# A change to a kernel

A Trainium2 kernel in Tile for eight cores. Each change is traced through the code before it is run; then its result is given, and at the end why.

## The inputs

From the reference program:

~~~python
kernel_name = 'mk_decoder_postln_d1_seqx_r8_bb0b5a'
~~~

The reference program's inputs, by name, type and shape, before any split over the cores:

~~~text
x: bfloat16 [16, 128, 128]
ctx_1024: bfloat16 [16, 128, 128]
L0_attn_Wq: bfloat16 [128, 128]
L0_attn_bq: bfloat16 [128]
L0_attn_Wk: bfloat16 [128, 128]
L0_attn_bk: bfloat16 [128]
L0_attn_Wv: bfloat16 [128, 128]
L0_attn_bv: bfloat16 [128]
L0_attn_Wo: bfloat16 [128, 128]
L0_attn_bo: bfloat16 [128]
L0_attn_Weq: bfloat16 [128, 128]
L0_attn_beq: bfloat16 [128]
L0_attn_Wek: bfloat16 [128, 128]
L0_attn_bek: bfloat16 [128]
L0_attn_amp_w: bfloat16 [16, 128]
L0_attn_amp_b: bfloat16 [16]
L0_attn_ph_w: bfloat16 [16, 128]
L0_attn_ph_b: bfloat16 [16]
L0_attn_mix_w: bfloat16 [16, 8, 8]
L0_attn_mix_b: bfloat16 [16, 8]
L0_attn_ln_g: bfloat16 [128]
L0_attn_ln_b: bfloat16 [128]
L0_xattn_Wq: bfloat16 [128, 128]
L0_xattn_bq: bfloat16 [128]
L0_xattn_Wk: bfloat16 [128, 128]
L0_xattn_bk: bfloat16 [128]
L0_xattn_Wv: bfloat16 [128, 128]
L0_xattn_bv: bfloat16 [128]
L0_xattn_Wo: bfloat16 [128, 128]
L0_xattn_bo: bfloat16 [128]
L0_ffn_gate_w: bfloat16 [16, 128]
L0_ffn_w1: bfloat16 [16, 128, 64]
L0_ffn_w3: bfloat16 [16, 128, 64]
L0_ffn_w2: bfloat16 [16, 64, 128]
~~~

## The kernel

This version passes the check below.

~~~python
from contextlib import ExitStack
import ml_dtypes
import numpy as np
from concourse import mybir
from concourse.libnrt import PhysicalAddress, get_dma_mask_from_physical, logical_to_physical_core_id
BF = mybir.dt.bfloat16
FH = mybir.dt.float16
F32 = mybir.dt.float32
I32 = mybir.dt.int32
ALU = mybir.AluOpType
AF = mybir.ActivationFunctionType
ET = mybir.EngineType
P = 128
H = 16
HD = 8
ISC = float(1.0 / np.sqrt(8.0))
RHI = 1e25
RT = float(np.sqrt(128.0))
R130 = float(np.sqrt(128.0 / 130.0))
def input_shard_spec():
    s = (("core_a", "core_b", "hbm"), None, None)
    return {"x": s, "ctx_1024": s}
def _tables():
    p = np.arange(P)
    mask4 = ((p[:, None] % 32) // 8 == np.arange(4)[None, :]).astype(np.float32)
    blk = ((p[:, None] // 8) == np.arange(H)[None, :]).astype(np.float32)
    sel = np.zeros((P, 8, P), np.float32)
    for a in range(8):
        for q in range(P):
            sel[2 * a + q // 64, a, q] = 1.0
    pos = 2 * (p % 64) + p // 64
    dec = 0.5 * np.exp(-0.1 * np.abs(pos[:, None] - pos[None, :]).astype(np.float32))
    bf = ml_dtypes.bfloat16
    return np.concatenate([mask4, blk], axis=1).astype(bf), sel.reshape(P, 1024).astype(bf), dec.astype(np.float32)
def _eps_cols():
    e = np.sqrt(64e-5)
    a = np.float16(e)
    return float(a), float(np.float16(e - float(a)))
def kernel(tc, ins, outs):
    nc = tc.nc
    out = outs[0]
    V, S, G, T = nc.vector, nc.scalar, nc.gpsimd, nc.tensor
    tb_np, sel_np, dec_np = _tables()
    tb_d = nc.inline_tensor(tb_np, name="c_tb")
    sel_d = nc.inline_tensor(sel_np, name="c_sel")
    dec_d = nc.inline_tensor(dec_np, name="c_dec")
    with (
        tc.sbuf_pool(name="const", bufs=1) as cp,
        tc.sbuf_pool(name="work", bufs=1) as wp,
        tc.sbuf_pool(name="exps", bufs=8) as ep,
        tc.psum_pool(name="sc", bufs=4) as scp,
        tc.psum_pool(name="mm", bufs=4) as mp,
        tc.manual_schedule(),
        ExitStack() as stack,
    ):
        def row(ap):
            return ap.rearrange("(o p) -> o p", o=1)
        def col(ap):
            return ap.rearrange("(p o) -> p o", o=1)
        A = lambda k: ins["L0_attn_" + k]
        X = lambda k: ins["L0_xattn_" + k]
        def load(eng, name, shape, src, dt=BF):
            t = cp.tile(shape, dt, name=name)
            eng.dma_start(out=t[:], in_=src)
            return t
        S.preload_act_table_set("silu_and_others")
        br = cp.tile([P, 160], BF, name="br")
        V.memset(br[:], 0.0)
        ones = cp.tile([P, 256], BF, name="ones")
        V.memset(ones[:], 1.0)
        apb = br[:, 0:32]
        xvrow = br[:, 32:160]
        sp, gp = nc.sync, nc.gpsimd
        x_sb = load(sp, "x_sb", [P, 2, P], ins["x"][:, :, :].rearrange("b t d -> t b d"))
        ident = cp.tile([P, P], BF, name="ident")
        G.memset(ident[:], 1.0)
        G.affine_select(out=ident[:], in_=ident[:], pattern=[[-1, P]], compare_op=ALU.is_equal, fill=0.0, base=0, channel_multiplier=1)
        Weq = load(gp, "Weq", [P, P], A("Weq")[:, :])
        tb = load(gp, "tb", [P, 20], tb_d[:, :])
        Wek = load(sp, "Wek", [P, P], A("Wek")[:, :])
        beq = load(gp, "beq", [P, 1], col(A("beq")[:]))
        bek = load(gp, "bek", [P, 1], col(A("bek")[:]))
        Wk = load(sp, "Wk", [P, P], A("Wk")[:, :])
        Wq = load(sp, "Wq", [P, P], A("Wq")[:, :])
        apw = cp.tile([32, P], BF, name="apw")
        sp.dma_start(out=apw[0:16, :], in_=A("amp_w")[:, :])
        sp.dma_start(out=apw[16:32, :], in_=A("ph_w")[:, :])
        gp.dma_start(out=apb[0:1, 0:16], in_=row(A("amp_b")[:]))
        gp.dma_start(out=apb[0:1, 16:32], in_=row(A("ph_b")[:]))
        bqc = load(gp, "bqc", [P, 1], col(A("bq")[:]))
        mixn = load(sp, "mixn", [P, HD], A("mix_w").rearrange("h o d -> (h o) d"))
        dec = load(sp, "dec", [P, P], dec_d[:, :], F32)
        Wv = load(sp, "Wv", [P, P], A("Wv")[:, :])
        rv = cp.tile([P, 256], BF, name="rv")
        bd = cp.tile([P, H, HD], BF, name="bd")
        G.tensor_tensor(bd[:], mixn[:].unsqueeze(1).to_broadcast([P, H, HD]), tb[:, 4:20].unsqueeze(2).to_broadcast([P, H, HD]), ALU.mult)
        G.tensor_copy(rv[:, 0:P], ident[:])
        bvc = load(gp, "bvc", [P, 1], col(A("bv")[:]))
        mbc = load(gp, "mbc", [P, 1], A("mix_b")[:, :].rearrange("h (d o) -> (h d) o", o=1))
        Wo = load(sp, "Wo", [P, P], A("Wo")[:, :])
        c_sb = load(sp, "c_sb", [P, 2, P], ins["ctx_1024"][:, :, :].rearrange("b t d -> t b d"))
        xWk = load(sp, "xWk", [P, P], X("Wk")[:, :])
        xWv = load(sp, "xWv", [P, P], X("Wv")[:, :])
        lnb = load(sp, "lnb", [P, P], row(A("ln_b")[:]).to_broadcast([P, P]))
        lng = load(sp, "lng", [P, P], row(A("ln_g")[:]).to_broadcast([P, P]))
        xWq = load(sp, "xWq", [P, P], X("Wq")[:, :])
        xWo = load(sp, "xWo", [P, P], X("Wo")[:, :])
        gw = load(sp, "gw", [16, P], ins["L0_ffn_gate_w"][:, :])
        boc = load(sp, "boc", [P, 1], col(A("bo")[:]))
        xbqc = load(sp, "xbqc", [P, 1], col(X("bq")[:]))
        sp.dma_start(out=xvrow[0:1, :], in_=row(X("bv")[:]))
        xboc = load(sp, "xboc", [P, 1], col(X("bo")[:]))
        w2 = load(sp, "w2", [P, 8, P], ins["L0_ffn_w2"][:, :, :].rearrange("(a e) i o -> (e i) a o", e=2))
        sel = load(sp, "sel", [P, 8, P], sel_d[:, :].rearrange("e (a q) -> e a q", a=8))
        w1 = load(sp, "w1", [P, 16, 64], ins["L0_ffn_w1"][:, :, :].rearrange("e h i -> h e i"))
        w3 = load(sp, "w3", [P, 16, 64], ins["L0_ffn_w3"][:, :, :].rearrange("e h i -> h e i"))
        pid = cp.tile([P, P], BF, name="pid")
        V.tensor_copy(pid[:].rearrange("p (s t) -> p s t", s=2), ident[:].rearrange("p (t s) -> p s t", s=2))
        nhz = cp.tile([P, 2], F32, name="nhz")
        V.memset(nhz[:, 0:1], -0.5)
        V.memset(nhz[:, 1:2], 0.0)
        nhalf = nhz[:, 0:1]
        vaug = wp.tile([P, 2, H, 9], FH, name="vaug")
        V.memset(vaug[:, :, :, 8:9], 1.0)
        v2aug = wp.tile([P, 2, H, 9], FH, name="v2aug")
        V.memset(v2aug[:, :, :, 8:9], 1.0)
        ea, eb = _eps_cols()
        epsc = cp.tile([P, 2], FH, name="epsc")
        V.memset(epsc[:], 0.0)
        for r, e in ((0, ea), (32, eb)):
            V.memset(epsc[r : r + 1, 0:1], e)
            V.memset(epsc[r : r + 1, 1:2], -e)
        em = [wp.tile([P, P], BF, name=f"em{b}") for b in range(2)]
        for b in range(2):
            V.memset(em[b][:], 0.0)
        every = wp.tile([64, 2, 8, 256], BF, name="every")
        FILL = {"s0": 2, "s1": 8, "x10": 15, "x11": 1, "c0": 2, "c1": 2, "x20": 2, "x21": 4, "ctx1": 6, "gpt1": 6, "q20": 4, "q21": 3}
        def warm(ap, n):
            for _ in range(n):
                T.matmul(ap, lhsT=ones[:, 0:P], rhs=ones[:, 0:P], start=True, stop=True, skip_group_check=True)
        def warmt(ap, n):
            idn = identh if ap.dtype == FH else ident
            for _ in range(n):
                T.transpose(ap, idn[:], idn[:])
        def tps(srcs, name="ps_t", dt=BF, idn=None):
            ps = mp.tile([P, len(srcs), P], dt, name=name, tag="mm")
            for i, s in enumerate(srcs):
                T.transpose(ps[:, i, : s.shape[0]], s, ident[: s.shape[0], : s.shape[0]])
            return ps
        def flat(t):
            return t.rearrange("p a b -> p (a b)")
        identh = cp.tile([P, P], FH, name="identh")
        V.tensor_copy(identh[:], ident[:])
        cen = cp.tile([P, P], BF, name="cen")
        V.tensor_scalar(cen[:], ident[:], -1.0 / P, None, ALU.add)
        cenh = cp.tile([P, P], FH, name="cenh")
        V.tensor_scalar(cenh[:], ident[:], -1.0 / P, None, ALU.add)
        xT = cp.tile([P, 2, P], BF, name="xT")
        xTf = flat(xT[:])
        psx = mp.tile([P, 2, P], F32, name="psx", tag="mm")
        warm(psx[:, 0, :], 16)
        for b in range(2):
            T.matmul(psx[:, b, :], lhsT=x_sb[:, b, :], rhs=pid[:], start=True, stop=True)
        V.tensor_copy(xT[:], psx[:])
        wA = cp.tile([P, 2, P], BF, name="wA")
        peq = scp.tile([P, 256], F32, name="peq", tag="sc")
        pek = scp.tile([P, 256], F32, name="pek", tag="sc")
        ps = mp.tile([P, 2, P], BF, name="ps_t", tag="mm")
        T.transpose(ps[:, 0, :], Wek[:], ident[:])
        warm(peq[:, 0:P], 3)
        T.transpose(ps[:, 1, :], Weq[:], ident[:])
        S.copy(wA[:], ps[:])
        maskrep = cp.tile([P, 4, P], FH, name="maskrep")
        V.tensor_copy(maskrep[:], tb[:, 0:4].unsqueeze(2).to_broadcast([P, 4, P]))
        warm(peq[:, 0:P], 5)
        for i, t in ((1, peq), (0, pek)):
            T.matmul(t[:], lhsT=wA[:, i, :], rhs=xTf, start=True, stop=True, skip_group_check=True)
        ekT = wp.tile([P, 256], FH, name="ekT")
        eqT = wp.tile([P, 256], FH, name="eqT")
        qT = wp.tile([P, 256], FH, name="qT")
        kT = wp.tile([P, 256], FH, name="kT")
        eqm = [wp.tile([P, 4, P], FH, name=f"eqm{b}") for b in range(2)]
        qm = [wp.tile([P, 4, P], FH, name=f"qm{b}") for b in range(2)]
        q2m = [wp.tile([P, 4, P], FH, name=f"q2m{b}") for b in range(2)]
        def masked(eng, dst, src):
            eng.tensor_tensor(dst[:], src.unsqueeze(1).to_broadcast([P, 4, P]), maskrep[:], ALU.mult)
        S.activation(eqT[:], peq[:], AF.Identity, bias=beq[:])
        wA2 = cp.tile([P, 2, P], BF, name="wA2")
        ps = tps([Wk[:], Wq[:]])
        S.activation(ekT[:], pek[:], AF.Identity, bias=bek[:])
        S.copy(wA2[:], ps[:])
        masked(V, eqm[0], eqT[:, 0:P])
        ps = tps([apw[:]])
        apT = cp.tile([P, 32], BF, name="apT")
        S.copy(apT[:], ps[:, 0, 0:32])
        pk_ = mp.tile([P, 256], F32, name="pk_", tag="mm")
        pq_ = mp.tile([P, 256], F32, name="pq_", tag="mm")
        mmp = [mp, "mm"]
        sct = {}
        ctxt = {}
        def hslice(j):
            return slice(32 * j, 32 * j + 32)
        def E(b, j):
            sc = scp.tile([P, 4, P], F32, name="sc", tag="sc")
            sct[b, j] = sc
            T.matmul(sc[:], lhsT=ekT[hslice(j), b * P : b * P + P], rhs=eqm[b][hslice(j)], start=True, stop=False, skip_group_check=True)
        def M(b, j):
            sc = sct[b, j]
            V.tensor_tensor(sc[:], sc[:], dec[:].unsqueeze(1).to_broadcast([P, 4, P]), ALU.mult)
        exs = {}
        def SM(b, j):
            sc = sct[b, j]
            T.matmul(sc[:], lhsT=kT[hslice(j), b * P : b * P + P], rhs=qm[b][hslice(j)], start=False, stop=True, skip_group_check=True)
        def EX(b, j):
            ex = ep.tile([P, 4, P], BF, name="ex")
            exs[b, j] = ex
            S.activation(ex[:], sct[b, j][:], AF.Exp, scale=ISC)
        def AVn(b):
            ctxt[b] = mmp[0].tile([P, H, 9], F32, name="ctx", tag=mmp[1])
        def AV(b, j, va):
            for h in range(4):
                T.matmul(ctxt[b][:, 4 * j + h, :], lhsT=exs[b, j][:, h, :], rhs=va[:, b, 4 * j + h, :], start=True, stop=True)
        def CS(b, js=range(4)):
            for j in js:
                sc = scp.tile([P, 4, P], F32, name="sc", tag="sc")
                T.matmul(sc[:], lhsT=k2T[hslice(j), b * P : b * P + P], rhs=q2m[b][hslice(j)], start=True, stop=True, skip_group_check=True)
                sct[b, j] = sc
        def CX(b, j):
            ex = ep.tile([P, 4, P], BF, name="ex")
            exs[b, j] = ex
            S.activation(ex[:], sct[b, j][:], AF.Exp, scale=ISC)
        rall = wp.tile([P, 4, H], F32, name="rall")
        t12 = wp.tile([P, 2, 2, H, HD], F32, name="t12")
        D = {}
        def n1(b, slot, name):
            ctx = ctxt[b]
            r = rall[:, slot, :]
            V.reciprocal(r, ctx[:, :, 8:9].rearrange("p h o -> p (h o)"))
            cn = wp.tile([P, H, HD], FH, name="cn_" + name)
            V.tensor_tensor(cn[:], ctx[:, :, 0:8], r.unsqueeze(2).to_broadcast([P, H, HD]), ALU.mult)
            D["cn", name] = cn
        def nT(name):
            pt = mmp[0].tile([P, P], FH, name="pt", tag=mmp[1])
            if mmp[1] == "mm":
                warmt(pt[:], FILL.get(name, 0))
            T.transpose(pt[:], D["cn", name][:].rearrange("p h d -> p (h d)"), identh[:])
            D["pt", name] = pt
        def n2(name, eng=None):
            ct = wp.tile([P, P], FH, name="ct_" + name)
            (S.copy if eng is S else V.tensor_copy)(ct[:], D["pt", name][:])
            D["ct", name] = ct
        def opre(name, res_l, res_r, bc, pool=None, tag=None):
            po = (pool or mmp[0]).tile([P, 130], F32, name="po", tag=tag or mmp[1])
            T.matmul(po[:, 128:130], lhsT=ones[:, 0:P], rhs=epsc[:], start=True, stop=True, skip_group_check=True)
            T.matmul(po[:, 0:P], lhsT=res_l, rhs=res_r, start=True, stop=False, skip_group_check=True)
            T.matmul(po[:, 0:P], lhsT=bc[:].to_broadcast([P, P]), rhs=cen[:], start=False, stop=False, skip_group_check=True)
            D["po", name] = po
        def opr(name, wo):
            T.matmul(D["po", name][:, 0:P], lhsT=D["ct", name][:], rhs=wo, start=False, stop=True, skip_group_check=True)
        def rstd(name):
            po = D["po", name]
            junk = wp.tile([P, 130], BF, name="jk_" + name)
            ss = wp.tile([P, 1], F32, name="ss_" + name)
            S.activation(junk[:], po[:], AF.Square, accum_out=ss[:])
            rs = wp.tile([P, 1], F32, name="rs_" + name)
            G.tensor_tensor(rs[:], ss[:], nhalf, ALU.pow)
            D["rs", name] = rs
        def rstd2(name, ks=range(3)):
            if 0 in ks:
                st = D["st", name] = wp.tile([P, 6], F32, name="st_" + name)
                V.bn_stats(st[:], D["po", name][:])
            if 1 in ks:
                mv = D["mv", name] = wp.tile([P, 2], F32, name="mv_" + name)
                V.bn_aggr(mv[:], D["st", name][:])
            if 2 in ks:
                rs = D["rs", name] = wp.tile([P, 1], F32, name="rs_" + name)
                G.tensor_tensor(rs[:], D["mv", name][:, 1:2], nhalf, ALU.pow)
        x1T = wp.tile([P, 2, P], FH, name="x1T")
        x2T = wp.tile([P, 2, P], FH, name="x2T")
        res = wp.tile([P, 2, P], BF, name="res")
        def z1(b):
            z = wp.tile([P, P], F32, name=f"z{b}")
            V.tensor_tensor(z[:], D["po", f"s{b}"][:, 0:P], lngs[:], ALU.mult)
            D["z", b] = z
        def z2(b):
            z = D["z", b]
            V.scalar_tensor_tensor(z[:], z[:], D["rs", f"s{b}"][:], xb[:, b, :], ALU.mult, ALU.add)
        def z3(b):
            st = wp.tile([P, 6], F32, name=f"st{b}")
            V.bn_stats(st[:], D["z", b][:])
            D["st", b] = st
        def z4(b):
            mv = wp.tile([P, 2], F32, name=f"mv{b}")
            V.bn_aggr(mv[:], D["st", b][:])
            D["mv", b] = mv
        def z5(b):
            r2 = wp.tile([P, 1], F32, name=f"r2{b}")
            ve = wp.tile([P, 1], F32, name=f"ve{b}")
            V.tensor_scalar(ve[:], D["mv", b][:, 1:2], 1e-5, None, ALU.add)
            G.tensor_tensor(r2[:], ve[:], nhalf, ALU.pow)
            D["r2", b] = r2
        def x1n(b):
            x1 = wp.tile([P, P], FH, name=f"x1{b}")
            V.tensor_scalar(x1[:], D["z", b][:], D["mv", b][:, 0:1], D["r2", b][:], ALU.subtract, ALU.mult)
            pt = mmp[0].tile([P, P], FH, name="pt", tag=mmp[1])
            if mmp[1] == "mm":
                warmt(pt[:], FILL.get(f"x1{b}", 0))
            T.transpose(pt[:], x1[:], identh[:])
            D["pt", f"x1{b}"] = pt
        def x1t(b):
            V.tensor_copy(x1T[:, b, :], D["pt", f"x1{b}"][:])
            pq2 = mmp[0].tile([P, P], F32, name="pq2", tag=mmp[1])
            if mmp[1] == "mm":
                warm(pq2[:], FILL.get(f"q2{b}", 0))
            T.matmul(pq2[:], lhsT=xWqT[:], rhs=x1T[:, b, :], start=True, stop=True)
            D["pq2", b] = pq2
        def q2(b):
            V.scalar_tensor_tensor(q2m[b][:], D["pq2", b][:].unsqueeze(1).to_broadcast([P, 4, P]), xbqc[:], maskrep[:], ALU.add, ALU.mult)
        def x2n(b):
            x2 = wp.tile([P, P], FH, name=f"x2{b}")
            V.tensor_scalar(x2[:], D["po", f"c{b}"][:, 0:P], D["rs", f"c{b}"][:], R130, ALU.mult, ALU.mult)
            pt = mmp[0].tile([P, P], FH, name="pt", tag=mmp[1])
            if mmp[1] == "mm":
                warmt(pt[:], FILL.get(f"x2{b}", 0))
            T.transpose(pt[:], x2[:], identh[:])
            D["pt", f"x2{b}"] = pt
        def x2t(b):
            V.tensor_copy(x2T[:, b, :], D["pt", f"x2{b}"][:])
        def g1(b):
            pl = mmp[0].tile([P, 16], F32, name="pl", tag=mmp[1])
            T.matmul(pl[:], lhsT=x2T[:, b, :], rhs=gwT[:], start=True, stop=True)
            m8 = wp.tile([P, 8], F32, name=f"m8{b}")
            V.max(m8[:], pl[:])
            t = wp.tile([P, 16], F32, name=f"t{b}")
            S.activation(t[:], pl[:], AF.Tanh, scale=-1.0, bias=m8[:, 0:1])
            D["g", b] = (pl, m8, t)
        def g2(b, k):
            pl, m8, t = D["g", b]
            if k == 0:
                D["dn", b] = wp.tile([P, 16], F32, name=f"dn{b}")
                D["ev", b] = wp.tile([P, 16], F32, name=f"ev{b}")
                D["sm", b] = wp.tile([P, 1], F32, name=f"sm{b}")
            dn, ev, sm = D["dn", b], D["ev", b], D["sm", b]
            if k == 0:
                V.tensor_scalar(dn[:], t[:], 1.0, None, ALU.add)
            elif k == 1:
                V.reciprocal(dn[:], dn[:])
            elif k == 2:
                V.scalar_tensor_tensor(dn[:], t[:], 1.0, dn[:], ALU.subtract, ALU.mult)
            elif k == 3:
                V.scalar_tensor_tensor(ev[:], pl[:], m8[:, 3:4], dn[:], ALU.is_ge, ALU.mult, accum_out=sm[:])
            elif k == 4:
                V.reciprocal(sm[:], sm[:])
            else:
                V.tensor_scalar(em[b][:, 0:16], ev[:], sm[:], None, ALU.mult)
        def g3a(b):
            pt = mmp[0].tile([P, P], BF, name="pt", tag=mmp[1])
            if mmp[1] == "mm":
                warmt(pt[:], FILL.get(f"gpt{b}", 0))
            T.transpose(pt[:], em[b][:], ident[:])
            D["gpt", b] = pt
        def g3b(b):
            scT = wp.tile([P, P], BF, name=f"scT{b}")
            V.tensor_copy(scT[:], D["gpt", b][:])
            D["scT", b] = scT
        def gu(b, c, n):
            t = scp.tile([P, 4, P], F32, name=n, tag="sc")
            D[n, b, c] = t
            w = w1 if n == "g" else w3
            for k in range(4):
                a = 4 * c + k
                T.matmul(t[:, k, :], lhsT=w[:, 2 * a : 2 * a + 2, :].rearrange("p e i -> p (e i)"), rhs=x2T[:, b, :], start=True, stop=True)
        def silu(b, c):
            sg = wp.tile([P, 4, P], BF, name=f"sg{b}{c}")
            S.activation(sg[:], D["g", b, c][:], AF.Silu)
            D["sg", b, c] = sg
        def uev(b, c):
            ue = wp.tile([P, 4, P], BF, name=f"ue{b}{c}")
            S.copy(ue[:], D["u", b, c][:])
            D["ue", b, c] = ue
        def mulu(b, c, eng=V):
            sg = D["sg", b, c]
            u = D["ue", b, c] if ("ue", b, c) in D else D["u", b, c]
            eng.tensor_tensor(sg[:], sg[:], u[:], ALU.mult)
        def pbm(b, c):
            pb = mmp[0].tile([P, 4, P], F32, name="pb", tag=mmp[1])
            for k in range(4):
                T.matmul(pb[:, k, :], lhsT=sel[:, 4 * c + k, :], rhs=D["scT", b][:], start=True, stop=True)
            D["pb", b, c] = pb
        def actm(b, c, ks=range(4), src=None):
            if ks[0] == 0:
                D["act", b, c] = wp.tile([P, 4, P], BF, name=f"act{b}{c}")
            k = slice(ks[0], ks[-1] + 1)
            V.tensor_tensor(D["act", b, c][:, k], D["sg", b, c][:, k], (src or D["pb", b, c])[:, k], ALU.mult)
        def pbev(b, c):
            t = wp.tile([P, 4, P], BF, name=f"pbe{b}{c}")
            S.copy(t[:], D["pb", b, c][:])
            return t
        def fpre(b, po=None):
            po = po or mmp[0].tile([P, 130], F32, name="po", tag=mmp[1])
            T.matmul(po[:, 128:130], lhsT=ones[:, 0:P], rhs=epsc[:], start=True, stop=True, skip_group_check=True)
            T.matmul(po[:, 0:P], lhsT=x2T[:, b, :], rhs=cenh[:], start=True, stop=False, skip_group_check=True)
            D["po", f"f{b}"] = po
        def w2m(b, c):
            po = D["po", f"f{b}"]
            for k in range(4):
                T.matmul(po[:, 0:P], lhsT=D["act", b, c][:, k, :], rhs=w2c[:, 4 * c + k, :], start=False, stop=c == 1 and k == 3, skip_group_check=True)
        def fin(b):
            V.tensor_scalar(res[:, b, :], D["po", f"f{b}"][:, 0:P], D["rs", f"f{b}"][:], RT, ALU.mult, ALU.mult)
        def send(b):
            recv = cc.sems[b]
            for arm in tc.SwitchCoreId([ET.Pool], n=128):
                rank = arm.logical % 8
                base = arm.logical - rank
                phys = [logical_to_physical_core_id(base + r, arm.node_id_4, trn_type="TRN2") for r in range(8)]
                masks = [get_dma_mask_from_physical(p, phys[0]) for p in phys]
                pa = PhysicalAddress.from_phys(phys[0])
                for i in range(2):
                    cc.remote_dma(every[:, b, rank, i * P : i * P + P], res[64 * i : 64 * i + 64, b, :], remote_sem=recv,
                                  pid=pa.pnc, routing_id=pa.rid, dma_engine_mask=masks[rank])
                if rank == 0:
                    cc.wait_inc(recv, 2 * sum(bin(m).count("1") for m in masks), acquire=[every[:]])
            ov = out[:, :, :].rearrange("(r b) (p s) d -> b p r (s d)", b=2, s=2)
            st = (nc.scalar if b else nc.sync).dma_start(out=ov[b], in_=every[:, b])
            if b == 1:
                tc.declare_no_dep(st.ins, D["store"], reason="the two stores write disjoint rows of out")
            D["store"] = st.ins
        def guard():
            ok = wp.tile([P, 64], BF, name="ok")
            lo = wp.tile([P, 64], BF, name="lo")
            rf = rall[:].rearrange("p s h -> p (s h)")
            G.tensor_scalar(lo[:], rf, 1e-30, None, ALU.is_ge)
            G.tensor_scalar(ok[:], rf, RHI, None, ALU.is_le)
            G.tensor_tensor(ok[:], ok[:], lo[:], ALU.mult)
            D["ok"] = ok
        def guard2():
            pc = mp.tile([1, 64], F32, name="pc", tag="mm")
            T.matmul(pc[:], lhsT=ones[:, 0:1], rhs=D["ok"][:], start=True, stop=True)
            jk = wp.tile([1, 64], F32, name="jk_ok")
            fl = wp.tile([1, 1], F32, name="fl")
            S.activation(jk[:], pc[:], AF.Copy, accum_out=fl[:])
            D["fl"] = fl
        def softq(b, j, sc, ctx, va):
            mx = wp.tile([P, 4], F32, name="mx")
            V.tensor_reduce(mx[:], sc[:], mybir.AxisListType.X, ALU.max)
            V.tensor_scalar(mx[:], mx[:], -ISC, None, ALU.mult)
            ex = ep.tile([P, 4, P], BF, name="ex")
            for m in range(4):
                S.activation(ex[:, m, :], sc[:, m, :], AF.Exp, scale=ISC, bias=mx[:, m : m + 1])
            tp = scp.tile([P, 4, P], BF, name="tp", tag="sc")
            for m in range(4):
                T.transpose(tp[:, m, :], ex[:, m, :], ident[:])
            ext = ep.tile([P, 4, P], BF, name="ex")
            V.tensor_copy(ext[:], tp[:])
            for m in range(4):
                T.matmul(ctx[:, 4 * j + m, :], lhsT=ext[:, m, :], rhs=va[:, b, 4 * j + m, :], start=True, stop=True)
        def slow():
            mmp[0], mmp[1] = scp, "sc"
            S.preload_act_table_set("exp_and_others")
            km1 = wp.tile([P, 4, P], FH, name="km1")
            km2 = wp.tile([P, 4, P], FH, name="km2")
            q2T = wp.tile([P, P], FH, name="q2T")
            for b in range(2):
                bs = slice(b * P, b * P + P)
                ctx = flat(D["pb", 1, b][:])[:, 0:144].rearrange("p (h d) -> p h d", d=9)
                ctxt[b] = ctx
                masked(V, km1, ekT[:, bs])
                masked(V, km2, kT[:, bs])
                for j in range(4):
                    sc = scp.tile([P, 4, P], F32, name="sc", tag="sc")
                    T.matmul(sc[:], lhsT=eqT[hslice(j), bs], rhs=km1[hslice(j)], start=True, stop=False, skip_group_check=True)
                    V.tensor_tensor(sc[:], sc[:], dec[:].unsqueeze(1).to_broadcast([P, 4, P]), ALU.mult)
                    T.matmul(sc[:], lhsT=qT[hslice(j), bs], rhs=km2[hslice(j)], start=False, stop=True, skip_group_check=True)
                    softq(b, j, sc, ctx, vaug)
                n1(b, b, f"s{b}")
                nT(f"s{b}")
                n2(f"s{b}")
                opre(f"s{b}", xT[:, b, :], cen[:], boc)
                opr(f"s{b}", wOc[:])
                rstd(f"s{b}")
                z1(b)
                z2(b)
                z3(b)
                z4(b)
                z5(b)
                x1n(b)
                x1t(b)
                S.activation(q2T[:], D["pq2", b][:], AF.Identity, bias=xbqc[:])
                masked(V, km1, k2T[:, bs])
                for j in range(4):
                    sc = scp.tile([P, 4, P], F32, name="sc", tag="sc")
                    T.matmul(sc[:], lhsT=q2T[hslice(j)], rhs=km1[hslice(j)], start=True, stop=True, skip_group_check=True)
                    softq(b, j, sc, ctx, v2aug)
                n1(b, 2 + b, f"c{b}")
                nT(f"c{b}")
                n2(f"c{b}")
                opre(f"c{b}", x1T[:, b, :], cenh[:], xboc)
                opr(f"c{b}", xWoc[:])
                rstd2(f"c{b}")
                x2n(b)
                x2t(b)
            S.preload_act_table_set("silu_and_others")
            for b in range(2):
                g1(b)
                for k in range(6):
                    g2(b, k)
                g3a(b)
                g3b(b)
                fpre(b, D["po", f"f{b}"])
                for c in range(2):
                    gu(b, c, "g")
                    gu(b, c, "u")
                    silu(b, c)
                    uev(b, c)
                    mulu(b, c)
                    pbm(b, c)
                    actm(b, c)
                    w2m(b, c)
            rstd("f0")
            fin(0)
            mmp[0], mmp[1] = mp, "mm"
        pap = mp.tile([P, 2, 2, 16], F32, name="pap", tag="mm")
        psm = mp.tile([P, P], F32, name="psm", tag="mm")
        warm(psm[:], 5)
        for j in range(4):
            E(0, j)
        for b in range(2):
            o = pap[:, b].rearrange("p a h -> p (a h)")
            T.matmul(o, lhsT=xT[:, b, :], rhs=apT[:], start=True, stop=False, skip_group_check=True)
            T.matmul(o, lhsT=ones[:, 0:P], rhs=apb, start=False, stop=True, skip_group_check=True)
        T.matmul(pk_[:], lhsT=wA2[:, 0, :], rhs=xTf, start=True, stop=True, skip_group_check=True)
        T.matmul(pq_[:], lhsT=wA2[:, 1, :], rhs=xTf, start=True, stop=True, skip_group_check=True)
        T.matmul(psm[:], lhsT=bd[:].rearrange("p h d -> p (h d)"), rhs=ident[:], start=True, stop=True)
        ta = wp.tile([P, 2, 16], F32, name="ta")
        th = wp.tile([P, 2, 16], F32, name="th")
        s1 = wp.tile([P, 2, 16], F32, name="s1")
        s2 = wp.tile([P, 2, 16], F32, name="s2")
        S.activation(th[:], pap[:, :, 1, :], AF.Tanh)
        S.activation(ta[:], pap[:, :, 0, :], AF.Tanh, scale=0.5)
        S.activation(s1[:], th[:], AF.Sin, scale=3.1415925)
        S.activation(s2[:], th[:], AF.Sin, scale=3.1415925 / 2)
        S.copy(kT[:], pk_[:])
        S.activation(qT[:], pq_[:], AF.Identity, bias=bqc[:])
        S.preload_act_table_set("exp_and_others")
        M(0, 0)
        M(0, 1)
        V.tensor_copy(rv[:, P:256], psm[:])
        psv = mp.tile([P, 256], F32, name="psv", tag="mm")
        warm(psv[:, 0:P], 6)
        T.matmul(psv[:], lhsT=Wv[:], rhs=rv[:], start=True, stop=True)
        wV = cp.tile([P, 256], FH, name="wV")
        S.copy(wV[:], psv[:])
        masked(G, eqm[1], eqT[:, P:256])
        c12 = wp.tile([P, 2, 2, 16], F32, name="c12")
        aa = wp.tile([P, 2, 16], F32, name="aa")
        G.tensor_scalar(aa[:], ta[:], 1.0, 0.15, ALU.add, ALU.mult)
        G.tensor_tensor(s2[:], s2[:], s2[:], ALU.mult)
        G.tensor_scalar(s2[:], s2[:], -2.0, 1.0, ALU.mult, ALU.add)
        G.tensor_tensor(c12[:, :, 0, :], s2[:], aa[:], ALU.mult)
        G.tensor_tensor(c12[:, :, 1, :], s1[:], aa[:], ALU.mult)
        lngs = cp.tile([P, P], F32, name="lngs")
        G.tensor_scalar(lngs[:], lng[:], RT, None, ALU.mult)
        G.memset(every[:, 0].rearrange("p r f -> p (r f)").bitcast(F32), 0.0)
        masked(V, qm[0], qT[:, 0:P])
        psw = mp.tile([P, P], F32, name="psw", tag="mm")
        pvs = [mp.tile([P, 256], F32, name="pv", tag="mm") for _ in range(2)]
        def pvpre(b):
            pv = pvs[b]
            T.matmul(pv[:], lhsT=bvc[:].to_broadcast([P, P]), rhs=rv[:], start=True, stop=False, skip_group_check=True)
            T.matmul(pv[:, 128:256], lhsT=mbc[:].to_broadcast([P, P]), rhs=ident[:], start=False, stop=False, skip_group_check=True)
        def pvm(b):
            T.matmul(pvs[b][:], lhsT=xT[:, b, :], rhs=wV[:], start=False, stop=True, skip_group_check=True)
        pvpre(0)
        pvpre(1)
        SM(0, 0)
        SM(0, 1)
        warm(psw[:], 6)
        EX(0, 0)
        M(0, 2)
        M(0, 3)
        EX(0, 1)
        wB = cp.tile([P, 2, P], BF, name="wB")
        psB = mp.tile([P, 2, P], BF, name="ps_t", tag="mm")
        wOc = cp.tile([P, P], FH, name="wOc")
        T.transpose(psB[:, 0, :], xWk[:], ident[:])
        T.transpose(psB[:, 1, :], xWv[:], ident[:])
        pvm(0)
        pvm(1)
        warm(psw[:], 3)
        masked(V, qm[1], qT[:, P:256])
        def vmix1(b):
            sup = pvs[b][:, 128:256].rearrange("p (h d) -> p h d", d=8)
            for a, lo, hi, off in ((1, 1, 8, -1), (1, 0, 1, 7), (0, 0, 8, 0)):
                V.tensor_tensor(t12[:, b, a, :, lo:hi], sup[:, :, lo + off : hi + off],
                                c12[:, b, a, :].unsqueeze(2).to_broadcast([P, H, hi - lo]), ALU.mult)
            G.tensor_tensor(t12[:, b, 0], t12[:, b, 0], t12[:, b, 1], ALU.add)
        def vmix3(b):
            V.tensor_tensor(vaug[:, b, :, 0:8], pvs[b][:, 0:128].rearrange("p (h d) -> p h d", d=8), t12[:, b, 0], ALU.add)
        vmix1(0)
        SM(0, 2)
        SM(0, 3)
        EX(0, 2)
        vmix1(1)
        E(1, 0)
        EX(0, 3)
        M(1, 0)
        warm(psw[:], 7)
        E(1, 1)
        M(1, 1)
        vmix3(0)
        E(1, 2)
        warm(psw[:], 5)
        T.matmul(psw[:], lhsT=Wo[:], rhs=cen[:], start=True, stop=True)
        S.copy(wB[:], psB[:])
        SM(1, 0)
        E(1, 3)
        EX(1, 0)
        S.copy(wOc[:], psw[:])
        M(1, 2)
        SM(1, 1)
        EX(1, 1)
        M(1, 3)
        AVn(0)
        for j in range(4):
            AV(0, j, vaug)
        cT = cp.tile([P, 2, P], BF, name="cT")
        ps = tps([c_sb[:, 0, :], c_sb[:, 1, :]])
        S.copy(cT[:], ps[:])
        AVn(1)
        SM(1, 2)
        EX(1, 2)
        G.memset(every[:, 1].rearrange("p r f -> p (r f)").bitcast(F32), 0.0)
        cc = stack.enter_context(tc.collective(replica_groups=[list(range(8))], shared_outs=[every[:]], sems=2))
        SM(1, 3)
        EX(1, 3)
        n1(0, 0, "s0")
        opre("s0", xT[:, 0, :], cen[:], boc, scp, "sc")
        psb = scp.tile([P, 2, P], F32, name="psb", tag="sc")
        T.matmul(psb[:], lhsT=pid[:], rhs=x_sb[:], start=True, stop=False)
        T.matmul(psb[:], lhsT=ident[:], rhs=lnb[:].unsqueeze(1).to_broadcast([P, 2, P]), start=False, stop=True)
        xb = wp.tile([P, 2, P], F32, name="xb")
        S.copy(xb[:], psb[:])
        nT("s0")
        vmix3(1)
        n2("s0")
        warm(flat(ctxt[1][:])[:, 0:P], 7)
        opr("s0", wOc[:])
        for j in range(4):
            AV(1, j, vaug)
        rstd("s0")
        z1(0)
        n1(1, 1, "s1")
        nT("s1")
        opre("s1", xT[:, 1, :], cen[:], boc, scp, "sc")
        z2(0)
        z3(0)
        n2("s1")
        opr("s1", wOc[:])
        z4(0)
        z5(0)
        rstd("s1")
        psw = tps([xWq[:]])
        xWqT = cp.tile([P, P], BF, name="xWqT")
        S.copy(xWqT[:], psw[:, 0, :])
        pk2 = mp.tile([P, 256], F32, name="pk2", tag="mm")
        T.matmul(pk2[:], lhsT=wB[:, 0, :], rhs=flat(cT[:]), start=True, stop=True)
        k2T = wp.tile([P, 256], FH, name="k2T")
        S.copy(k2T[:], pk2[:])
        xWoc = cp.tile([P, P], FH, name="xWoc")
        psw = mp.tile([P, P], F32, name="psw", tag="mm")
        T.matmul(psw[:], lhsT=xWo[:], rhs=cen[:], start=True, stop=True)
        S.copy(xWoc[:], psw[:])
        psw = tps([gw[:]])
        gwT = cp.tile([P, 16], BF, name="gwT")
        S.activation(gwT[:], psw[:, 0, 0:16], AF.Copy, scale=0.5)
        w2j = wp.tile([P, P], BF, name="w2j")
        w2s = cp.tile([P, 8, 1], F32, name="w2s")
        for a in range(4):
            S.activation(w2j[:], w2[:, a, :], AF.Copy, scale=1.0 / P, accum_out=w2s[:, a, :])
        z1(1)
        x1n(0)
        z2(1)
        z3(1)
        x1t(0)
        z4(1)
        z5(1)
        for a in range(4, 8):
            S.activation(w2j[:], w2[:, a, :], AF.Copy, scale=1.0 / P, accum_out=w2s[:, a, :])
        q2(0)
        pv2 = mp.tile([P, 2, P], F32, name="pv2", tag="mm")
        warm(pv2[:, 0, :], 9)
        CS(0)
        x1n(1)
        for b in range(2):
            T.matmul(pv2[:, b, :], lhsT=ones[:, 0:P], rhs=xvrow, start=True, stop=False, skip_group_check=True)
            T.matmul(pv2[:, b, :], lhsT=cT[:, b, :], rhs=wB[:, 1, :], start=False, stop=True, skip_group_check=True)
        x1t(1)
        for j in range(4):
            CX(0, j)
        V.tensor_copy(v2aug[:, :, :, 0:8], pv2[:].rearrange("p b (h d) -> p b h d", d=8))
        q2(1)
        w2c = cp.tile([P, 8, P], FH, name="w2c")
        for a in range(0, 8, 2):
            G.tensor_tensor(w2c[:, a : a + 2], w2[:, a : a + 2], w2s[:, a : a + 2].to_broadcast([P, 2, P]), ALU.subtract)
        AVn(0)
        warm(flat(ctxt[0][:])[:, 0:P], 4)
        AV(0, 0, v2aug)
        AV(0, 1, v2aug)
        CS(1, range(3))
        AV(0, 2, v2aug)
        AV(0, 3, v2aug)
        CS(1, [3])
        n1(0, 2, "c0")
        opre("c0", x1T[:, 0, :], cenh[:], xboc)
        nT("c0")
        n2("c0")
        AVn(1)
        warm(flat(ctxt[1][:])[:, 0:P], 8)
        opr("c0", xWoc[:])
        CX(1, 0)
        CX(1, 1)
        CX(1, 2)
        CX(1, 3)
        S.preload_act_table_set("silu_and_others")
        rstd2("c0")
        warm(flat(ctxt[1][:])[:, 0:P], FILL["ctx1"])
        for j in range(4):
            AV(1, j, v2aug)
        n1(1, 3, "c1")
        guard()
        opre("c1", x1T[:, 1, :], cenh[:], xboc)
        nT("c1")
        x2n(0)
        n2("c1")
        x2t(0)
        opr("c1", xWoc[:])
        rstd2("c1", [0])
        g1(0)
        rstd2("c1", [1, 2])
        gu(0, 0, "g")
        gu(0, 0, "u")
        silu(0, 0)
        g2(0, 0)
        g2(0, 1)
        gu(0, 1, "g")
        gu(0, 1, "u")
        uev(0, 0)
        x2n(1)
        g2(0, 2)
        g2(0, 3)
        x2t(1)
        g2(0, 4)
        g2(0, 5)
        silu(0, 1)
        uev(0, 1)
        mulu(0, 0, G)
        mulu(0, 1, G)
        g1(1)
        gu(1, 0, "g")
        g3a(0)
        g3b(0)
        silu(1, 0)
        gu(1, 0, "u")
        uev(1, 0)
        g2(1, 0)
        g2(1, 1)
        g2(1, 2)
        pbm(0, 0)
        pbm(0, 1)
        g2(1, 3)
        actm(0, 0, range(2))
        g2(1, 4)
        actm(0, 0, range(2, 4))
        g2(1, 5)
        mulu(1, 0, G)
        gu(1, 1, "g")
        silu(1, 1)
        gu(1, 1, "u")
        uev(1, 1)
        g3a(1)
        g3b(1)
        mulu(1, 1, G)
        pbm(1, 0)
        actm(0, 1)
        actm(1, 0)
        pbm(1, 1)
        fpre(0)
        w2m(0, 0)
        w2m(0, 1)
        pbe = pbev(1, 1)
        rstd("f0")
        guard2()
        actm(1, 1, src=pbe)
        fpre(1)
        w2m(1, 0)
        w2m(1, 1)
        fin(0)
        bad = nc.values_load(D["fl"][0:1, 0:1].bitcast(I32), min_val=0, max_val=0x46000000, engines=[ET.DVE, ET.Activation, ET.PE, ET.Pool],
                             skip_runtime_bounds_check_because="a sum of 8192 flags, 0x46000000 as a float when all hold")
        with tc.If(bad < 0x46000000, preferred_fallthrough_block=False):
            slow()
        rstd("f1")
        fin(1)
        send(0)
        send(1)
~~~

## The check

Each version is built for the chip and then run in the instruction-level simulator with its race detector on. The run must end, and the outputs must be finite and agree with the reference within bounds. A version can fail by a data race, a semaphore race, a deadlock, NaN or inf, wrong values, a read of memory that it has not written, or a refusal by the build. The simulator fills memory that was never written with NaN and refuses most reads of bytes that still belong to an earlier tile. Tile gives a tile its slot at its first write; tiles of one tag take their slots in the order in which the code first writes them, while other ready work may be reordered; a deadlock over slots is found when the kernel is built.

## Change 1, to the kernel above

~~~diff
--- before.py
+++ after.py
@@ -758,41 +758,40 @@
         g1(1)
         gu(1, 0, "g")
         g3a(0)
+        gu(1, 0, "u")
+        gu(1, 1, "g")
+        silu(1, 0)
+        g2(1, 0)
         g3b(0)
-        silu(1, 0)
-        gu(1, 0, "u")
-        uev(1, 0)
-        g2(1, 0)
         g2(1, 1)
         g2(1, 2)
+        uev(1, 0)
         pbm(0, 0)
         pbm(0, 1)
+        gu(1, 1, "u")
         g2(1, 3)
+        g2(1, 4)
         actm(0, 0, range(2))
-        g2(1, 4)
-        actm(0, 0, range(2, 4))
         g2(1, 5)
         mulu(1, 0, G)
-        gu(1, 1, "g")
         silu(1, 1)
-        gu(1, 1, "u")
         uev(1, 1)
         g3a(1)
+        actm(0, 0, range(2, 4))
         g3b(1)
+        guard2()
+        pbm(1, 0)
+        pbm(1, 1)
+        actm(0, 1)
         mulu(1, 1, G)
-        pbm(1, 0)
-        actm(0, 1)
-        actm(1, 0)
-        pbm(1, 1)
         fpre(0)
         w2m(0, 0)
         w2m(0, 1)
-        pbe = pbev(1, 1)
+        actm(1, 0)
         rstd("f0")
-        guard2()
-        actm(1, 1, src=pbe)
         fpre(1)
         w2m(1, 0)
+        actm(1, 1)
         w2m(1, 1)
         fin(0)
         bad = nc.values_load(D["fl"][0:1, 0:1].bitcast(I32), min_val=0, max_val=0x46000000, engines=[ET.DVE, ET.Activation, ET.PE, ET.Pool],
~~~

### Trace

1. Hunk contents, in order.
 - `gu(1, 0, "u")` and `gu(1, 1, "g")` move up behind `g3a(0)` (tag "sc", 4 slots). `silu(1, 0)` now follows them, and `g2(1, 0)` precedes `g3b(0)`.
 - `uev(1, 0)` moves after `g2(1, 2)`; `gu(1, 1, "u")` moves after `pbm(0, 1)`.
 - `g2(1, 4)` moves ahead of `actm(0, 0, range(2))`; `actm(0, 0, range(2, 4))` moves behind `g3a(1)`.
 - `guard2()` (tile pc, tag "mm", 4 slots) moves ahead of `pbm(1, 0)`; `pbm(1, 1)` moves ahead of `actm(0, 1)`; `mulu(1, 1, G)` follows that.
 - `actm(1, 0)` moves after `w2m(0, 1)`. `pbev(1, 1)` goes; `actm(1, 1)` now reads PSUM and sits after `w2m(1, 0)`.

2. Tag "sc". The first-write order stays 10g, 10u, 11g, 11u. The four preceding tiles are 00g, 00u, 01g and 01u, read by `silu(0, 0)`, `uev(0, 0)`, `silu(0, 1)` and `uev(0, 1)`. All four reads are written before `gu(1, 0, "g")`, so the three early `gu` calls take slots whose releases depend on earlier ScalarE work only. 11u takes the fourth slot. ScalarE's `silu(0, 1)` and `uev(0, 1)` need only matmuls already written, so there is no circle. All four tiles have readers (`silu`, `uev`) before the If, so slow() finds the tag free.

3. Inputs of the early matmuls: `x2T[:, 1, :]` is written by `x2t(1)`, which is above `g1(1)`. w1 and w3 are loads from the start. Nothing is read before its write.

4. Tag "mm", new order: pl1, gpt0, pb00, pb01, gpt1, pc, pb10, pb11, po f0, po f1. Walking live tiles:
 - at pb01: pl1 (until `g2(1, 3)`), pb00, pb01; gpt0 was read by `g3b(0)`;
 - at gpt1: pb00 (its second half is still unread), pb01, gpt1; pl1 ended at `g2(1, 3)`;
 - at pc: pb01, pc; pb00 ended at `actm(0, 0, range(2, 4))` and gpt1 at `g3b(1)`;
 - at pb11: pb01, pb10, pb11; pc was read by guard2's own Copy;
 - at f0: pb10, pb11, f0; at f1: pb10, pb11, f0, f1, exactly four.
 Never more than four.

5. Could pb11 be given pb01's slot, whose reader `actm(0, 1)` is now written later? If so, TensorE would wait for VectorE. `actm(0, 1)` needs `mulu(0, 1, G)`, `pbm(0, 1)` and the VectorE work ahead of it, the latest being `g3b(1)`, which needs `g3a(1)`. All of that is on TensorE before `pbm(1, 1)`. The wait would end. Step 4 also shows a free slot, so that wait is not even required by count.

6. Do pb10 and pb11 have to outlive the main path? slow() takes `ctx = flat(D["pb", 1, b][:])`, and `fpre(b, D["po", f"f{b}"])` reuses both po tiles. These are the four tiles of step 4. pc comes before them, and nothing else asks for "mm" until the If ends. The slow path writes ctx after the `actm(1, 0)` and `actm(1, 1)` reads, an order Tile tracks.

7. Is `actm(1, 1)` legal without pbe? `(src or D["pb", b, c])` selects the fp32 PSUM tile, with sg bf16 in SBUF as the other operand. The Trainium skill allows a VectorE instruction one tensor input from PSUM; there is one. Output act is bf16 in SBUF. Keeping fp32 selection values instead of a bf16 copy cannot worsen the result noticeably. `ks=range(4)` creates the act tile, and `w2m(1, 1)` comes after it.

8. GpSimd must not see PSUM. mulu chooses ue only if `("ue", b, c) in D`. `uev(1, 0)` is above `mulu(1, 0, G)`, and `uev(1, 1)` is above `mulu(1, 1, G)`. Both therefore read SBUF.

9. Router steps for b=1: `g2(1, 0)` creates dn, ev, sm and reads t from `g1(1)`. The order k=0..5 is preserved, and em[1] is complete before `g3a(1)`. scT1 from `g3b(1)` precedes both `pbm(1, ·)`. Closed.

10. act 00: `range(2)` creates the tile after `pbm(0, 0)`, and `range(2, 4)` fills the rest before `w2m(0, 0)`. act 01 is ready before `w2m(0, 1)`, and act 10 before `w2m(1, 0)`.

11. guard2 earlier: ok comes from `guard()`, placed after `n1(1, 3, "c1")`, so all four rall slots exist. The fl write on ScalarE precedes `values_load`, and the sum is the same. Copy, Silu and Square appear in the same table phase as before, without a new preload.

12. Banks: two live PSUM tiles do not share one. Accumulation in po f0 and f1 keeps its start and stop order. The send semaphores are untouched.

13. Weighing: the riskiest new access is the direct PSUM read in `actm(1, 1)`, together with pb11 allocated before pb01's last read. `D["pb", b, c]` staying live under the four-tile count, and `actm(0, 1)` depending on earlier work only, close it. No fault was found; a pass is expected, with a small residue for how the builder handles slots.

Verdict before the run: it passes the check (chance of passing: 90 in 100).

### Result

The version passed the check.

## Why change 1 passed

A near version deadlocked:

~~~text
concourse.bass_interp.DeadlockException: Deadlock detected!
Tile pc_935 (needed by I-936, InstMatmult from kernel.py::438) is waiting for a slot of tag 'mm' of pool 'mm' (bufs=4); all of that tag's slots are held by pb_900, pb_914, po_905, po_928.
If the tiles on a line above must be live at the same time, raise bufs= for their tag or give some of them another tag.
Core 0, ins I-939, InstActivation from kernel.py::441 deadlocked waiting for instruction I-936, InstMatmult from kernel.py::438 to complete in instruction I-939
Core 0, ins I-942, InstMatmult from kernel.py::407 deadlocked waiting for instruction I-936, InstMatmult from kernel.py::438 to start in instruction I-942
[cut]
~~~

From that version to this one:

~~~diff
--- before.py
+++ after.py
@@ -780,16 +780,16 @@
         actm(0, 0, range(2, 4))
         g3b(1)
+        guard2()
+        pbm(1, 0)
+        pbm(1, 1)
         actm(0, 1)
         mulu(1, 1, G)
-        pbm(1, 0)
         fpre(0)
         w2m(0, 0)
+        w2m(0, 1)
         actm(1, 0)
-        pbm(1, 1)
-        w2m(0, 1)
         rstd("f0")
         fpre(1)
         w2m(1, 0)
-        guard2()
         actm(1, 1)
         w2m(1, 1)
~~~

The place most easily broken is the slot for `pc`. Tag "mm" has `bufs=4`, and `slow()` reuses four tiles of it: `D["pb", 1, b]` for both b, and `D["po", f"f{b}"]` for both b. These stay live at least until the `tc.If` ends; `rstd("f1")` and `fin(1)` read the second `po` even after it. The If tests `bad`, which is loaded from `D["fl"]`, which `guard2()` computes from `pc`. `pc` must therefore get its slot before all four are taken.

Here `guard2()` stands before `pbm(1, 0)`, `pbm(1, 1)`, `fpre(0)` and `fpre(1)`, and its Copy activation reads `pc` and frees the slot. The four long-lived tiles then fill the tag exactly.

The near version wrote `guard2()` after `fpre(1)` and `w2m(1, 0)`. Its message has `pc_935` waiting while `pb_900, pb_914, po_905, po_928` hold all slots. Their rising numbers follow that version's order `pbm(1, 0)`, `fpre(0)`, `pbm(1, 1)`, `fpre(1)`, so these are the two b=1 `pb` tiles and the two `po` tiles. `actm(1, 0)` had already read the first `pb`, so on the printed code only `slow()` keeps it. That release lies behind `pc` itself: a circle. The deciding rule, that a tile waits while its tag's slots are all held, comes from the message; the lifetimes come from the code.

On a chip. No chip run of this version is shown, and a pass in the simulator leaves that open.

The trace in hindsight. Steps 4 and 6 decided it: `pc` gone before pb10, then exactly four tiles, and "pc comes before them". The recount agrees: three tiles live at pb11, three at f0, four at f1.

Step 5 has one false phrase: "All of that is on TensorE". `mulu(0, 1, G)` runs on GpSimd and `g3b(1)` on VectorE; only `pbm(0, 1)` and `g3a(1)` are TensorE work. Its conclusion stands, since all of these are written before `pbm(1, 1)`.

Step 13 named the PSUM read in `actm(1, 1)` and pb11's early slot as riskiest; the near run shows it was the place of `pc`. The result settles the doubt about how the builder handles slots here.

To carry over. When a small flag tile shares a tag with tiles that a later conditional reuses, check that the flag tile is written and read before those tiles fill every slot, because the condition itself depends on it.
